# A change to a kernel

A Trainium2 kernel in raw Bass. Each change is traced through the code before it is run; then its result is given, and at the end why.

## The inputs

From the reference program:

~~~python
kernel_name = 'mk_conv_attn_hybrid_d2_conv_nchw384_r2_a39cf0'
~~~

The reference program's inputs, by name, type and shape:

~~~text
x: float32 [16, 192, 32, 32]
L0_conv_row_a_logit: float32 [16]
L0_conv_row_U: float32 [16, 8]
L0_conv_row_V: float32 [16, 8]
L0_conv_row_Win: float32 [16, 192]
L0_conv_row_bin: float32 [16]
L0_conv_row_Wg: float32 [16, 192]
L0_conv_row_bg: float32 [16]
L0_conv_row_Wout: float32 [192, 16]
L0_conv_row_bout: float32 [192]
L0_conv_row_Wskip: float32 [192, 192]
L0_conv_row_bskip: float32 [192]
L0_conv_col_a_logit: float32 [16]
L0_conv_col_U: float32 [16, 8]
L0_conv_col_V: float32 [16, 8]
L0_conv_col_Win: float32 [16, 192]
L0_conv_col_bin: float32 [16]
L0_conv_col_Wg: float32 [16, 192]
L0_conv_col_bg: float32 [16]
L0_conv_col_Wout: float32 [192, 16]
L0_conv_col_bout: float32 [192]
L0_conv_col_Wskip: float32 [192, 192]
L0_conv_col_bskip: float32 [192]
L0_conv_g1_w: float32 [32, 192]
L0_conv_g1_b: float32 [32]
L0_conv_g2_w: float32 [192, 32]
L0_conv_g2_b: float32 [192]
L0_conv_norm_w: float32 [192]
L0_conv_norm_b: float32 [192]
L1_attn_Wq: float32 [192, 192]
L1_attn_bq: float32 [192]
L1_attn_Wk: float32 [192, 192]
L1_attn_bk: float32 [192]
L1_attn_Wv: float32 [192, 192]
L1_attn_bv: float32 [192]
L1_attn_Wo: float32 [192, 192]
L1_attn_bo: float32 [192]
L1_ffn_gate_w: float32 [192, 4]
L1_ffn_gate_b: float32 [4]
L1_ffn_w1: float32 [4, 192, 768]
L1_ffn_b1: float32 [4, 768]
L1_ffn_w2: float32 [4, 768, 192]
L1_ffn_b2: float32 [4, 192]
~~~

## The kernel

This version passes the check below. Parts that the changes do not touch are left out, as marked.

~~~python
from contextlib import ExitStack
import concourse.bass as bass
from concourse import mybir
F32 = mybir.dt.float32
F16 = mybir.dt.float16
BF16 = mybir.dt.bfloat16
I32 = mybir.dt.int32
ALU = mybir.AluOpType
ACT = mybir.ActivationFunctionType
AX = mybir.AxisListType
B, C, GH, GW = 16, 192, 32, 32
T = GH * GW
NT = T // 128
NP = NT // 2
HC = C // 2
S = 16
KP, KC = 128 // S, GW // (128 // S)
HEADS, HD = 6, 32
HH = HEADS // 2
PAD = 16
QB = 93
NB = (T - 1) // QB
KW = QB + 2 * PAD
KS = KW + 1
QS = QB + 1
E, HID = 4, 768
HK = HID // 128
NH = 512
GROUP = C // 32
BS = 512
NSEL = 4
NSEL_END = 10
XRING = 4
CAP = B * T + BS
SLOT_ROW = 400
WROW = 6400
W_A, W_2H, W_2L, W_B2, W_B1 = 0, 3840, 4992, 6144, 6336
LINKS_0, LINKS_1, LINKS = 72, 67, 73
X_UP, W_UP, H_UP = 1024.0, 64.0, 8.0
NEG = -1e30
PER = dict(
    x_loaded=16, gn_channel=1, gn_mean=1, gn_spread=1, gn_var=1, gn_eps=1, gn_rstd=1, xg_ready=2, xs_ready=2,
    proj_done=1, tanh_done=1, gu_ready=2, gu_moved=16 * 2 * KP, scan_done=1, hs_copied=1, hs_rows_moved=16 * KP,
    hs_cols_moved=16 * KP, hs_permuted=1, hs_placed=16, xgT_done=NP, h1_read=NP, mixln_eps=1, mixln_rstd=1, h1_pre=1,
    h1_gelu=1, h1T_done=1, h1T_copied=1, mix_done=NP, mix_tanh=NP, mixed=NP,
    ln1_eps=1, ln1_rstd=1, ln1_mean=1, ln1_shift=1, xn1_ready=2, xn1T_done=1,
    win_act=1, win_dve=1, piece_done=18, piece_act=9, piece_dve=9,
    score_done=2 * NB, max_done=2 * NB, exp_done=2 * NB, pT_done=2 * NB, pT_copied=2 * NB, pv_done=NB,
    o_normed=NB, cls_weight=1, cls_exp=1, cls_coef=1, cls_spread=1, cls_ready=1, oT_done=6, oT_copied=6,
    wo_done=NP, x2_ready=NP, ln2_eps=2, ln2_rstd=2, xn2_ready=2, xn2T_done=2, xnT_ready=2,
# ... lines 51 to 53 left out
BLOCK = dict(ffn1_done=HK, gelu_done=HK, hh_ready=HK, hl_ready=HK, ffn2_chunk=HK, y_ready=1, added=16 * 4)
def window_view(t, offset, dims):
    base = t[:]
    return bass.AP(tensor=base.tensor, offset=base.offset + offset, ap=[[base.ap[0][0], dims[0]]] + dims[1:])
def hybrid_kernel(nc, x, proj_w, y_wa, y_wb, y_scale, eye, gavg, cavg, norm_w, norm_b, g1_wT, g1_b, g2_wT, bias_row,
# ... lines 59 to 61 left out
    with ctx:
        def sb(name, shape, dt=F32):
            return ctx.enter_context(nc.sbuf_tensor(name, shape, dt))
        def sem(name):
            return ctx.enter_context(nc.semaphore(name))
        EYE = sb("EYE", [128, 128])
        EYEB = sb("EYEB", [128, QS], BF16)
        GAVG = sb("GAVG", [HC, HC])
        MASKB = sb("MASKB", [128, 3, HH * KS], BF16)
        PROJ = sb("PROJ", [128, 2, 128])
        WY = sb("WY", [128, 2, C])
# ... lines 73 to 75 left out
        SCAN = sb("SCAN", [128, 2, 2 * KC - 1, 128])
        WQ, WK, WV, WO = (sb(n, [128, 2, C]) for n in ("WQ", "WK", "WV", "WO"))
        BQ, BQS, BK, BV = (sb(n, [HC, 2]) for n in ("BQ", "BQS", "BK", "BV"))
        ONES3 = sb("ONES3", [3, 128], BF16)
        ROWS3 = sb("ROWS3", [3, 6 * C], BF16)
        WB = sb("WB", [128, 2, WROW], F16)
        B1 = sb("B1", [128, E * HK])
        GATEW = sb("GATEW", [HC, 2, E])
        GB = sb("GB", [128, E])
        BEFORE, AFTER = sb("BEFORE", [128, E, E]), sb("AFTER", [128, E, E])
        MHALF = sb("MHALF", [128, 8])
        KON = sb("KON", [128, 68])
        THR_FULL, THR_ANY, JS = KON[:, 0:7], KON[:, 7:14], KON[:, 14:24]
        JROW = KON[:, 24:44].rearrange("p (j v) -> p j v", v=2)
        EROW, EBASE, SIDX, TOK, TRASH = (KON[:, a:b] for a, b in ((44, 48), (48, 52), (52, 56), (56, 64), (64, 68)))
        TRIB, ONESB = sb("TRIB", [128, 128], BF16), sb("ONESB", [128, 128], BF16)
        ONE4 = sb("ONE4", [128, E])
        ONE32 = sb("ONE32", [1, HD])
        SPARES = sb("SPARES", [1, 2])
        SPARE, PSPARE = SPARES[:, 0:1], SPARES[:, 1:2]
        XR = sb("XR", [HC, 2, T])
        XG = sb("XG", [128, 2, T])
        XS = sb("XS", [HC, 2, T])
        GST = sb("GST", [HC, 2, 2, 6])
        MV = sb("MV", [HC, 2, 2])
        GM, GD, GV, GR, GR1, GNB = (sb(n, [HC, 2]) for n in ("GM", "GD", "GV", "GR", "GR1", "GNB"))
        TGU = sb("TGU", [128, T])
        TG, GU = TGU[64:128, :], TGU[0:64, :]
        HST = TGU[0:S, :].rearrange("s (w h) -> s w h", w=GW)
        GUP = sb("GUP", [128, 2, KC, GW])
        HSP = sb("HSP", [128, 2, KC, GW])
        TST = sb("TST", [128, NT, 6])
        TMV = sb("TMV", [128, NT, 2])
        TV, TR, NMR = sb("TV", [128, NT]), sb("TR", [128, NT]), sb("NMR", [128, NT])
        GTST, GTMV = sb("GTST", [128, NT, 6]), sb("GTMV", [128, NT, 2])
        GTV, GTR = sb("GTV", [128, NT]), sb("GTR", [128, NT])
        H1 = sb("H1", [128, NT, 32])
        H1T = sb("H1T", [128, 2, 128])
        TM = sb("TM", [128, 2 * C])
        EM = sb("EM", [128, 2 * C])
        X1 = sb("X1", [128, NT, C])
        XN = sb("XN", [128, NT, C])
        X2 = sb("X2", [128, NT, C])
        HST2 = XN[0:S].rearrange("s a b -> s (a b)")[:, 0:T]
        XW = sb("XW", [128, 2, NB, KS])
        QT = sb("QT", [128, 2, NB, QS])
        KBD = sb("KBD", [128, 2, NB, HH, KS])
        VW = sb("VW", [KS, NB, C])
        NMX = sb("NMX", [QS, NB, 2, HH])
        DEN = sb("DEN", [QS, NB, 2, HH])
        RDEN = sb("RDEN", [QS, NB, 2, HH])
        PSPT = sb("PSPT", [128, 2 * HH * (KS + QS)])
        PS = PSPT[:, 0:2 * HH * KS].rearrange("p (a h k) -> p a h k", a=2, h=HH)
        PT = PSPT[0:KS, 2 * HH * KS:].rearrange("p (a h q) -> p a h q", a=2, h=HH)
        XNT = PSPT[0:HC, 0:2 * NH].rearrange("p (j t) -> p j t", j=2)
        OS = XW[:].rearrange("p a b k -> p (a b k)")[:, 0:NB * C].rearrange("p (b c) -> p b c", b=NB)
        OT = QT[:].rearrange("p a b q -> p (a b q)")[:, 0:2 * T].rearrange("p (a t) -> p a t", a=2)
        CM = sb("CM", [1, HEADS])
        CW = sb("CW", [1, NB, HEADS])
        CSUM = sb("CSUM", [1, HEADS])
        OC, OC1 = sb("OC", [HC, 2, NB]), sb("OC1", [HC, 2])
        XROW = sb("XROW", [128, NT, SLOT_ROW], F16)
        XROWF = XROW[:].rearrange("p t r -> p (t r)").bitcast(F32).rearrange("p (t r) -> p t r", t=NT)
        GATE = XROWF[:, :, C:C + E]
        ROWTOK = XROW[:].rearrange("p t r -> p (t r)").bitcast(I32).rearrange("p (t r) -> p t r", t=NT)[:, :, C + E]
        XT = sb("XT", [128, XRING, 3, BS], F16)
        META = sb("META", [128, XRING, 4, 8])
        METAH = META[:].rearrange("p r q c -> p (r q c)").bitcast(F16).rearrange("p (r q c) -> p r q c", r=XRING, q=4)
        METAI = META[:].rearrange("p r q c -> p (r q c)").bitcast(I32).rearrange("p (r q c) -> p r q c", r=XRING, q=4)
        Y = sb("Y", [128, 2, 4, C])
        YG, YP = sb("YG", [128, 2, 4]), sb("YP", [128, 4, E])
        SC = sb("SC", [128, NT, E])
        SE = sb("SE", [128, NT, E])
        SM = sb("SM", [128, NT])
        CMPA, CMPB = sb("CMPA", [128, NT, E, E]), sb("CMPB", [128, NT, E, E])
        WIN = sb("WIN", [128, NT, E])
        WINB = sb("WINB", [128, NT, E], BF16)
        SLOT = sb("SLOT", [128, NT, E])
        SMAX, SSUM = sb("SMAX", [128, NT]), sb("SSUM", [128, NT])
        IDX = sb("IDX", [128, 2, NT], I32)
        TOKF = sb("TOKF", [128, NT])
        FILL, DONE = sb("FILL", [128, E]), sb("DONE", [128, E])
        PEND, FULL, FSUM, FEX = (sb(n, [128, E]) for n in ("PEND", "FULL", "FSUM", "FEX"))
        FCMP = sb("FCMP", [128, E, 7])
        AFTERJ = sb("AFTERJ", [128, NSEL_END, E + 1])
        PICK = sb("PICK", [128, NSEL_END, E])
        VAL = sb("VAL", [128, 3, E])
        PVAL = sb("PVAL", [128, NSEL_END, 3, E])
        PSEL = sb("PSEL", [128, NSEL_END, 3])
        SCHED = sb("SCHED", [128, NSEL_END, 2], I32)
        JVAL = sb("JVAL", [128, NSEL_END, 2])
        ENDS = sb("ENDS", [128, E], I32)
        LIMIT = sb("LIMIT", [128, NSEL_END])
        VALID, TOKT = sb("VALID", [128, 4], I32), sb("TOKT", [128, 2, 4], I32)
        HF = sb("HF", [128, 2, NH])
        HHI = sb("HHI", [128, 2, NH], F16)
        HLO = sb("HLO", [128, 2, NH], F16)
        PSUM = ctx.enter_context(nc.psum_tensor("PSUM", [128, 8, 512], F32))
        with ExitStack() as setup:
            def ssem(name):
                return setup.enter_context(nc.semaphore(name))
# ... lines 177 to 179 left out
            Y_A, Y_B = XN[0:113, 0:2, 0:C], XN[0:113, 2:4, 0:C]
            YSC = SM[0:113, 0:1]
            NW, NBI, CAVG = GM[:], GD[:], XN[0:HC, 4, 0:HC]
            G1W = X1[0:HC, 0, 0:64].rearrange("p (j o) -> p j o", j=2)
            G1N = X1[0:HC, 1, 0:64].rearrange("p (j o) -> p j o", j=2)
            NBB = X1[0:HC, 2:4, 0:128]
            G1B = XN[0:1, 5, 0:32]
            ONE1 = XN[0:1, 5, 32:160]
            PW = OS[0:2 * S, :, :].rearrange("p a b -> p (a b)")[:, 0:32 * 32].rearrange("p (k s) -> p k s", k=32)
            MIR = XG[0:2 * S, :, :].rearrange("p a b -> p (a b)")[:, 0:63 * 32].rearrange("p (k s) -> p k s", k=63)
            SV = GUP[0:S, 0, 0, 0:2 * S]
            SU = GUP[0:S, 0, 1, 0:2 * S]
            SA = GUP[0:2 * S, 0, 2, 0:1]
            SIG = GUP[0:2 * S, 0, 2, 1:2]
            DIA = GUP[0:2 * S, 0, 3, 0:2 * S]
            AT = GUP[0:2 * S, 1, 0, 0:2 * S]
            ROW = XR[0:1, 0:2, :].rearrange("p a b -> p (a b)")[:, 0:6 * C]
            ROWR = XS[0:1, 0:2, :].rearrange("p a b -> p (a b)")[:, 0:6 * C]
            ROWP = QT[0:1, :, :, :].rearrange("p a b c -> p (a b c)")[:, 0:9 * C].bitcast(BF16)
            with nc.Block() as block:
# ... lines 200 to 209 left out
                def _(sp):
# ... lines 211 to 217 left out
                    for kind in range(2):
                        for i in range(KP):
                            first = kind * S * 63 * 32 + kind * S + (31 - 24 - i) * 32
                            src = bass.AP(tensor=powers.tensor, offset=powers.offset + first,
                                          ap=[[63 * 32, S], [32, (2 * KC - 1) * KP], [1, S]])
                            sp.dma_start(SCAN[S * i:S * i + S, kind, :, :].rearrange("p d (k s) -> p (d k) s", k=KP),
# ... lines 224 to 230 left out
                    def link(ins):
                        n_dve[0] += 1
                        ins.then_inc(dve_step, 1)
                        dve.wait_ge(dve_step, n_dve[0])
# ... lines 235 to 306 left out
                def _(act):
                    act.wait_ge(loaded, 16 * len(small))
                    act.activation(SIG, SA, ACT.Tanh, scale=0.5).then_inc(act_step, 1)
# ... lines 310 to 340 left out
        def at(name, i, k):
            return i * PER[name] + k
        def first(i):
            return isinstance(i, int) and i == 0
        def last(i):
            return isinstance(i, int) and i == B - 1
        def second(i):
            return isinstance(i, int) and i == 1
        def blocks_of(i):
            return 1 if second(i) else NSEL_END if isinstance(i, int) and i == B else NSEL
        def block_number(i, j):
            return 0 if second(i) else i * NSEL + (j - 7)
        def upto(name, i, j, k=0):
            per = BLOCK[name]
            return k if second(i) else i * (NSEL * per) + ((j - 7) * per + k)
        def xslot(i, j):
            return 0 if second(i) else (j + 1) % XRING
        def wslot(i, j):
            return 0 if second(i) else (j + 1) % 2
        def x_uses(i, j):
            return 1 if second(i) else i + (-1 + (j + 1) // XRING)
        def w_uses(i, j):
            return 1 if second(i) else i * 2 + (-3 + (j + 1) // 2)
        def bank(n):
            return PSUM[:, n, :]
        def empty(n):
            for _ in range(n):
                yield
        def finish(works):
            works = list(works)
            while works:
                works = [work for work in works if next(work, works) is not works]
        def step(works, times=1):
            for _ in range(times):
                for work in works:
                    next(work, None)
        STEPS_AHEAD = 2
        STEPS = [(1, n % 2) if n < 17 else (2, 1) for n in range(NSEL * HK)] + [(1, 1)]
        def windows(copy, j, part, give):
            if part == 0:
                copy(XW[0:HC, j, 1:NB - 1, 0:KW],
                     window_view(PSUM, j * T + QB - PAD + 1, [HC, [QB, NB - 2], [1, KW]]))
                return
            copy(XW[0:HC, j, 0, PAD - 1:KW], window_view(PSUM, j * T, [HC, [1, KW - PAD + 1]]))
            last = (NB - 1) * QB - PAD + 1
            copy(XW[0:HC, j, NB - 1, 0:T - last], window_view(PSUM, j * T + last, [HC, [1, T - last]]))
            copy(XW[0:HC, j, :, KW], window_view(PSUM, j * T, [HC, [0, NB]])).then_inc(give, 1)
        SPANS = [(0, 4), (4, 8), (8, NB)]
        PIECES = 18
# ... lines 390 to 423 left out
        O_COL = HH * QS
        X2_FREE = ["x2a_free", "x2b_free"]
        WO_BANK = [3, 2, 4, 5]
        OSPANS = [(5, 8), (8, NB)]
        def oT_piece(n):
            return (n // 2, OSPANS[n % 2], n) if n < 4 else (n - 4, (0, OSPANS[0][0]), n - 4)
        def evacuate_oT(eng, n, i):
            oh, (b0, b1), at_bank = oT_piece(n)
            eng.wait_ge(s["oT_done"], at("oT_done", i, n + 1))
            src = bank(at_bank)[0:HC, 0:(b1 - b0) * QS].rearrange("p (b q) -> p b q", q=QS)
            dst = OT[0:HC, oh, 1 + b0 * QB:1 + b1 * QB].rearrange("p (b q) -> p b q", q=QB)
            if eng is act_engine:
                eng.activation(dst, src[:, :, 1:QS], ACT.Identity, bias=BV[:, oh:oh + 1])
                last = eng.copy(OC[:, oh, b0:b1], src[:, :, 0])
            else:
                eng.tensor_scalar(dst, src[:, :, 1:QS], BV[:, oh:oh + 1], None, ALU.add)
                last = eng.tensor_copy(OC[:, oh, b0:b1], src[:, :, 0])
            last.then_inc(s["oT_copied"], 1)
        PIECE = 768
        PIECES_W = [(e, n) for e in range(E) for n in range(5)]
        STAGE = [HF[:].rearrange("p a b -> p (a b)")[:, 0:PIECE], Y[:, 0].rearrange("p a b -> p (a b)")]
        weights_loaded, weights_split = [sem("weights_loaded0"), sem("weights_loaded1")], sem("weights_split")
        weights_stored = sem("weights_stored")
        def wb_f32(ws):
            return WB[:, ws, :].bitcast(F32)
        block = ctx.enter_context(nc.Block())
        @block.sync
        def _(sp):
# ... lines 452 to 465 left out
            def tokens(i, j):
                if j >= NSEL:
                    sp.wait_ge(f["ffn1_done"], upto("ffn1_done", i, j - XRING, HK))
                    sp.wait_ge(f["added"], upto("added", i, j - XRING, 16 * 4))
                row = sp.value_load(SCHED[0:1, j, 0:1], min_val=0, max_val=E * CAP - BS)
                k = xslot(i, j)
                sp.dma_start_transpose(XT[:, k, :, :], slots[bass.ds(row, BS), 0:2 * C]).then_inc(x_loaded[k], 16)
                sp.dma_start(METAI[:, k, :, 0:5],
                             slots[bass.ds(row, BS), 2 * C:2 * C + 10].bitcast(I32).rearrange("(q p) c -> p q c", p=128)
                             ).then_inc(x_loaded[k], 16)
            def expert(i, j):
                if j >= 2:
                    sp.wait_ge(f["ffn2_chunk"], upto("ffn2_chunk", i, j - 2, HK))
                sp.sem_inc(w_chosen, 1)
                row = sp.value_load(SCHED[0:1, j, 1:2], min_val=0, max_val=(E - 1) * 128)
                k = wslot(i, j)
                sp.dma_start(WB[:, k, :].bitcast(I32), weights[bass.ds(row, 128), :]).then_inc(w_loaded[k], 16)
            def selected(i):
                if second(i):
                    sp.wait_ge(weights_stored, 16 * E)
                sp.wait_ge(s["scattered"], at("scattered", i, 0))
                sp.wait_ge(s["sched_ready"], at("sched_ready", i, 0))
                if isinstance(i, int) and i == B:
                    sp.wait_ge(ends_cleared, 16 * E)
                for j in range(min(blocks_of(i), 2)):
                    expert(i, j)
                for j in range(min(blocks_of(i), XRING)):
                    tokens(i, j)
            def clear_ends():
                sp.wait_ge(s["sched_ready"], at("sched_ready", B, 0))
                zeros = X1[:].rearrange("p a b -> p (a b)").bitcast(I32)[:, 0:4 * (SLOT_ROW // 2)]
                for e in range(E):
                    row = sp.value_load(ENDS[0:1, e:e + 1], min_val=0, max_val=E * CAP - BS)
                    sp.dma_start(slots[bass.ds(row, BS), :].bitcast(I32).rearrange("(q p) c -> p q c", p=128),
                                 zeros.rearrange("p (q c) -> p q c", q=4)).then_inc(ends_cleared, 16)
            state_moves(0)
            state_moves(1)
            selected(1)
            state_moves(2)
            for i in range(2, B - 1):
                selected(i)
                state_moves(i + 1)
                expert(i, 2)
                expert(i, 3)
            selected(B - 1)
            expert(B - 1, 2)
            expert(B - 1, 3)
            clear_ends()
            selected(B)
            for j in range(2, NSEL_END):
                expert(B, j)
                if j + 2 >= XRING and j + 2 < NSEL_END:
                    tokens(B, j + 2)
        @block.gpsimd
        def _(pool):
            def rstd(i, dst, src, width, wait, give, k=1):
                pool.wait_ge(s[wait], at(wait, i, k))
                pool.tensor_tensor(dst, src, MHALF[0:dst.shape[0], 0:width], ALU.pow).then_inc(s[give], 1)
            def token_rstd(i, half):
                tiles = slice(4 * half, 4 * half + 4)
                rstd(i, TR[:, tiles], TV[:, tiles], 4, "ln2_eps", "ln2_rstd", 2 - half)
            def conv_states(i):
                rstd(i, GTR[:], GTV[:], NT, "mixln_eps", "mixln_rstd")
                pool.wait_ge(s["hs_rows_moved"], at("hs_rows_moved", i, 16 * KP))
                if not first(i):
                    pool.wait_ge(s["xn2T_done"], at("xn2T_done", i, 0))
                pool.tensor_tensor(PSPARE, PSPARE, PSPARE, ALU.mult)
                pool.tensor_copy(HST2.rearrange("s (h w) -> s h w", h=GH), HST.rearrange("s w h -> s h w")
                                 ).then_inc(s["hs_permuted"], 1)
            def conv_tokens(i):
                rstd(i, TR[:], TV[:], NT, "ln1_eps", "ln1_rstd")
                pool.wait_ge(s["ln1_rstd"], at("ln1_rstd", i, 1))
                pool.wait_ge(s["ln1_mean"], at("ln1_mean", i, 1))
                pool.tensor_tensor(NMR[:], NMR[:], TR[:], ALU.mult).then_inc(s["ln1_shift"], 1)
            def scatter(i):
                if not second(i):
                    pool.wait_ge(f["added"], upto("added", i, 0))
                pool.wait_ge(s["slots_ready"], at("slots_ready", i, 0))
                pool.sem_inc(moves_begun, 1)
                for k in range(2):
                    for t in range(NT):
                        pool.indirect_dma_start(
                            slots[:, :].bitcast(I32), bass.IndirectOffsetOnAxis(IDX[:, k, t:t + 1], 0),
                            XROW[:, t, :].bitcast(I32), None,
                            bounds_check=E * CAP - 1, oob_is_err=False).then_inc(s["scattered"], 16)
            def add(i, j, last_blocks=False):
                for half in range(2):
                    pool.wait_ge(s[X2_FREE[half]], at(X2_FREE[half], i, 1))
                if not second(i):
                    pool.wait_ge(f["added"], upto("added", i, j))
                pool.wait_ge(f["y_ready"], upto("y_ready", i, j, 1))
                pool.sem_inc(moves_begun, 1)
                for q in range(4):
                    row = TOKT[:, j % 2, q:q + 1] if last_blocks else METAI[:, xslot(i, j), q, E:E + 1]
                    pool.indirect_dma_start(
                        out[:, :], bass.IndirectOffsetOnAxis(row, 0), Y[:, wslot(i, j), q, :], None,
                        bounds_check=B * T + BS - 1, oob_is_err=True, compute_op=ALU.add).then_inc(f["added"], 16)
            def image(i):
                if not first(i):
                    scatter(i)
                if not last(i):
                    rstd(i + 1, GR[:], GV[:], 2, "gn_eps", "gn_rstd")
                token_rstd(i, 1)
                token_rstd(i, 0)
                if not last(i):
                    conv_states(i + 1)
                if not first(i):
                    add(i, 0)
                if not last(i):
                    conv_tokens(i + 1)
                if not first(i):
                    for j in range(1, blocks_of(i)):
                        add(i, j)
            rstd(0, GR[:], GV[:], 2, "gn_eps", "gn_rstd")
            conv_states(0)
            conv_tokens(0)
            image(0)
            image(1)
            for i in range(2, B - 1):
                image(i)
            image(B - 1)
            scatter(B)
            for j in range(NSEL_END):
                add(B, j, last_blocks=True)
            pool.wait_ge(f["added"], upto("added", B, NSEL_END))
        @block.scalar
        def _(act):
            def load(i):
                if not first(i):
                    act.wait_ge(s["xs_ready"], at("xs_ready", i, 0))
                act.dma_start(XR[:], x[bass.ds(i, 1)].rearrange("o p j t -> (o p) j t")).then_inc(s["x_loaded"], 16)
            def states_tanh(i):
                act.wait_ge(s["proj_done"], at("proj_done", i, 1))
                act.activation(TG.rearrange("p (a b) -> p a b", a=2), PSUM[64:128, 0:2, :], ACT.Tanh, scale=0.5
                               ).then_inc(s["tanh_done"], 1)
            def conv(i):
                yield from empty(5)
                act.wait_ge(s["scan_done"], at("scan_done", i, 1))
                act.activation(HSP[:].rearrange("p a b c -> p (a b c)"), PSUM[:, 3, 0:2 * KC * GW], ACT.Copy
                               ).then_inc(s["hs_copied"], 1)
                yield
                yield from empty(2)
                act.wait_ge(s["h1_pre"], at("h1_pre", i, 1))
                act.activation(H1[:], H1[:], ACT.Gelu).then_inc(s["h1_gelu"], 1)
                yield
                act.wait_ge(s["h1T_done"], at("h1T_done", i, 1))
# ... lines 612 to 640 left out
            def gelu(i, j, k):
                act.wait_ge(f["ffn1_done"], upto("ffn1_done", i, j, k + 1))
                if not second(i) or k >= 2:
                    act.wait_ge(f["hl_ready"], upto("hl_ready", i, j, k - 1))
                bias = wb_f32(wslot(i, j))[:, W_B1 // 2 + k:W_B1 // 2 + k + 1]
                act.activation(HF[:, k % 2, :], PSUM[:, 4 + k % 2, :], ACT.Gelu, scale=1 / (X_UP * W_UP),
                               bias=bias).then_inc(f["gelu_done"], 1)
            def store(i, half):
                act.wait_ge(s["x2_ready"], at("x2_ready", i, 4 - 2 * half))
                tiles = slice(NT // 2 * half, NT // 2 * (half + 1))
                rows = out[bass.ds(i * T, T), :].rearrange("(p t) c -> p t c", t=NT)
                act.dma_start(rows[:, tiles, :], X2[:, tiles, :]).then_inc(s[X2_FREE[half]], 16)
            def turned_tokens(i, half):
                act.wait_ge(s["xn2T_done"], at("xn2T_done", i, 2 - half))
                act.activation(XNT, PSUM[0:HC, 2 * half:2 * half + 2, :], ACT.Copy).then_inc(s["xnT_ready"], 1)
            def route_exp(i):
                act.wait_ge(s["route_shift"], at("route_shift", i, 0))
                act.activation(SE[:], SC[:], ACT.Exp).then_inc(s["route_exp"], 1)
            def attention(i):
                if not last(i):
                    load(i + 1)
                if not first(i):
                    route_exp(i)
                for b in range(NB):
                    for n in (2 * b, 2 * b + 1):
                        act.wait_ge(s["max_done"], at("max_done", i, n + 1))
                        if n >= 2:
                            act.wait_ge(s["pT_done"], at("pT_done", i, n - 1))
# ... lines 669 to 676 left out
                act.activation(CW[:], CW[:], ACT.Exp).then_inc(s["cls_exp"], 1)
                if not last(i):
                    states_tanh(i + 1)
                turned_tokens(i, 1)
                store(i, 1)
            def rest(i):
                yield from empty(2)
                evacuate_oT(act, 4, i)
                yield
                yield from empty(4)
                store(i, 0)
                yield
                yield
                turned_tokens(i, 0)
                yield
            def experts(i, *side):
                step(side, STEPS_AHEAD)
                for n in range(blocks_of(i) * HK):
                    gelu(i, *divmod(n, HK))
                    step(side, sum(STEPS[n % len(STEPS)]))
                finish(side)
            def load_weights(n):
                e, p = PIECES_W[n]
                src = (w1[:, (e * 3 + p) * PIECE:(e * 3 + p + 1) * PIECE] if p < 3 else
                       w2[:, e * HK * C + (p - 3) * 3 * C:e * HK * C + (p - 2) * 3 * C])
                if n >= 2:
                    act.wait_ge(weights_split, n - 1)
                act.dma_start(STAGE[n % 2][:, 0:src.shape[1]], src).then_inc(weights_loaded[n % 2], 16)
            def store_weights(e):
                act.wait_ge(weights_split, 5 * (e + 1))
                act.dma_start(weights[e * 128:(e + 1) * 128, :], WB[:, e % 2, :].bitcast(I32)).then_inc(weights_stored, 16)
# ... lines 708 to 711 left out
            for n, _ in enumerate(conv(0)):
                m = n // 2 + 2
                if n % 2 == 1 and m < len(PIECES_W):
                    if m % 5 == 1 and m > 5:
                        store_weights(m // 5 - 1)
                    load_weights(m)
# ... lines 718 to 733 left out
        def _(dve):
            def link(ins):
                links[0] += 1
                ins.then_inc(dve_link, 1)
                dve.wait_ge(dve_link, link_base[0] + links[0])
            def aggregate(tiles, tst, tmv, tv, eps, eps_sem):
                dve.memset(SPARE, 0.0)
                for t in range(*tiles):
                    last = dve.bn_aggr(tmv[:, t, :], tst[:, t, :])
                link(last)
                dve.tensor_scalar(tv[:, slice(*tiles)], tmv[:, slice(*tiles), 1], eps, None, ALU.add
                                  ).then_inc(s[eps_sem], 1)
            def norm_stats(src, tiles, eps, eps_sem):
                for t in range(*tiles):
                    last = dve.bn_stats(TST[:, t, :], src[:, t, :])
                link(last)
                aggregate(tiles, TST, TMV, TV, eps, eps_sem)
            def norm_tokens(src, tiles):
                for t in tiles:
                    last = dve.tensor_scalar(XN[:, t, 0:C], src[:, t, :], TMV[:, t, 0:1], TR[:, t:t + 1],
                                             ALU.subtract, ALU.mult)
                return last
            def norm_channels(i):
                dve.wait_ge(s["x_loaded"], at("x_loaded", i, 16))
                for j in range(2):
                    for h in range(2):
                        last = dve.bn_stats(GST[:, j, h, :], XR[:, j, 512 * h:512 * h + 512])
                link(last)
                dve.memset(SPARE, 0.0)
                for j in range(2):
                    last = dve.bn_aggr(MV[:, j, :], GST[:, j, :, :].rearrange("p a b -> p (a b)"))
                last.then_inc(s["gn_channel"], 1)
            def norm_spread(i):
                dve.wait_ge(s["gn_channel"], at("gn_channel", i, 1))
                dve.wait_ge(s["gn_mean"], at("gn_mean", i, 1))
                link(dve.tensor_copy(GM[:], PSUM[0:HC, 3, 0:2]))
                link(dve.tensor_tensor(GD[:], MV[:, :, 0], GM[:], ALU.subtract))
                link(dve.tensor_tensor(GD[:], GD[:], GD[:], ALU.mult))
                dve.tensor_tensor(GD[:], GD[:], MV[:, :, 1], ALU.add).then_inc(s["gn_spread"], 1)
            def norm_variance(i):
                dve.wait_ge(s["gn_var"], at("gn_var", i, 1))
                dve.tensor_scalar(GV[:], PSUM[0:HC, 3, 2:4], 1e-5, None, ALU.add).then_inc(s["gn_eps"], 1)
            def norm_image(i):
                dve.wait_ge(s["gn_rstd"], at("gn_rstd", i, 1))
                if not first(i):
                    dve.wait_ge(s["mix_done"], at("mix_done", i, 0))
                for j in range(2):
                    dve.tensor_scalar(XG[0:HC, j, :], XR[:, j, :], GM[:, j:j + 1], GR[:, j:j + 1], ALU.subtract,
                                      ALU.mult).then_inc(s["xg_ready"], 1)
            def add_image(i):
                link(dve.scalar_tensor_tensor(GNB[:], GM[:], -1.0, GR[:], ALU.mult, ALU.mult))
                link(dve.tensor_scalar(GR1[:], GR[:], 1.0, None, ALU.add))
                for j in range(2):
                    dve.tensor_scalar(XS[0:HC, j, :], XR[:, j, :], GR1[:, j:j + 1], GNB[:, j:j + 1], ALU.mult,
                                      ALU.add).then_inc(s["xs_ready"], 1)
# ... lines 789 to 844 left out
            def split(i, j, k):
                dve.wait_ge(f["gelu_done"], upto("gelu_done", i, j, k + 1))
                if not second(i) or k >= 2:
                    dve.wait_ge(f["ffn2_chunk"], upto("ffn2_chunk", i, j, k - 1))
                dve.tensor_scalar(HHI[:, k % 2, :], HF[:, k % 2, :], H_UP, None, ALU.mult
                                  ).then_inc(f["hh_ready"], 1)
                dve.wait_ge(f["hh_ready"], upto("hh_ready", i, j, k + 1))
                dve.scalar_tensor_tensor(HLO[:, k % 2, :], HF[:, k % 2, :], H_UP, HHI[:, k % 2, :], ALU.mult,
                                         ALU.subtract).then_inc(f["hl_ready"], 1)
            def block_gates(i, j):
                dve.wait_ge(x_loaded[xslot(i, j)], 32 * x_uses(i, j))
                link(dve.tensor_tensor(YP[:], META[:, xslot(i, j), :, 0:E],
                                       PICK[:, j, :].unsqueeze(1).broadcast_to((128, 4, E)), ALU.mult))
                link(dve.tensor_reduce(YG[:, wslot(i, j), :], YP[:], AX.X, ALU.add))
            def block_rows(j):
                if j >= 2:
                    dve.wait_ge(f["added"], upto("added", B, j - 2, 16 * 4))
                dve.tensor_scalar(VALID[:], SIDX, LIMIT[:, j:j + 1], None, ALU.is_lt)
                link(dve.tensor_copy(TOKT[:, j % 2, :], TRASH))
                link(dve.copy_predicated(TOKT[:, j % 2, :], VALID[:], METAI[:, xslot(B, j), :, E]))
            def block_out(i, j):
                dve.wait_ge(f["ffn2_chunk"], upto("ffn2_chunk", i, j, HK))
                if j >= 2:
                    dve.wait_ge(f["added"], upto("added", i, j - 2, 16 * 4))
                ws = wslot(i, j)
                dve.tensor_tensor(Y[:, ws, :, :].rearrange("p (a b) c -> p a b c", a=2),
                                  PSUM[:, 6:8, 0:2 * C].rearrange("p a (b c) -> p a b c", b=2),
                                  YG[:, ws, :].rearrange("p (a b) -> p a b", a=2).unsqueeze(3).broadcast_to(
                                      (128, 2, 2, C)), ALU.mult).then_inc(f["y_ready"], 1)
            def attention(i):
                before, following = not first(i), not last(i)
                def copy_turned(n):
                    dve.wait_ge(s["pT_done"], at("pT_done", i, n + 1))
                    dve.tensor_copy(PT[:, n % 2, :, :], PSUM[0:KS, 2 + n % 2, 0:HH * QS].rearrange(
                        "p (h q) -> p h q", h=HH)).then_inc(s["pT_copied"], 1)
                def normalize(b):
                    dve.wait_ge(s["exp_done"], at("exp_done", i, 2 * b + 2))
                    link(dve.reciprocal(RDEN[:, b, :, :], DEN[:, b, :, :]))
                    dve.wait_ge(s["pv_done"], at("pv_done", i, b + 1))
                    dve.tensor_tensor(OS[0:QS, b, :].rearrange("p (h d) -> p h d", h=HEADS),
                                      PSUM[0:QS, 2, O_COL:O_COL + C].rearrange("p (h d) -> p h d", h=HEADS),
                                      RDEN[:, b, :, :].rearrange("p a h -> p (a h)").unsqueeze(2).broadcast_to(
                                          (QS, HEADS, HD)), ALU.mult).then_inc(s["o_normed"], 1)
                for b in range(NB + 1):
                    if following and b == 3:
                        norm_spread(i + 1)
                    if b < NB:
                        for n in (2 * b, 2 * b + 1):
                            dve.wait_ge(s["score_done"], at("score_done", i, n + 1))
                            dve.tensor_reduce(NMX[:, b, n % 2, :],
                                              PSUM[0:QS, n % 2, 0:HH * KS].rearrange("p (h k) -> p h k", h=HH),
                                              AX.X, ALU.max, negate=True).then_inc(s["max_done"], 1)
                    if following and b == 3:
                        norm_variance(i + 1)
                    if b >= 1:
                        copy_turned(2 * b - 2)
                        copy_turned(2 * b - 1)
                        normalize(b - 1)
                    if before and b == 0:
                        gates(i)
                    if before and b == 2:
                        positions(i)
                        schedule(i)
                    if following and b == 1:
                        norm_channels(i + 1)
                    if following and b == 7:
                        norm_image(i + 1)
                    if following and b == 8:
                        add_image(i + 1)
                for n in (1, 3):
# ... lines 915 to 937 left out
            def add_attention(i, tp):
                pair = slice(2 * tp, 2 * tp + 2)
                k = (tp + 2) % 4
                dve.wait_ge(s["wo_done"], at("wo_done", i, k + 1))
                dve.tensor_tensor(X2[:, pair, :].rearrange("p a b -> p (a b)"),
                                  X1[:, pair, :].rearrange("p a b -> p (a b)"),
                                  PSUM[:, WO_BANK[tp], 0:2 * C], ALU.add).then_inc(s["x2_ready"], 1)
            def token_rows(i, half):
                tiles = slice(4 * half, 4 * half + 4)
                dve.wait_ge(s["xn2_ready"], at("xn2_ready", i, 2 - half))
                if half == 1 and not first(i):
                    dve.wait_ge(s["scattered"], at("scattered", i, 0))
                link(dve.tensor_scalar(XROW[:, tiles, 0:C], XN[:, tiles, 0:C], X_UP, None, ALU.mult))
                dve.scalar_tensor_tensor(XROW[:, tiles, C:2 * C], XN[:, tiles, 0:C], X_UP, XROW[:, tiles, 0:C],
                                         ALU.mult, ALU.subtract)
            def route(i, half):
                tiles = slice(4 * half, 4 * half + 4)
                dve.wait_ge(s["route_done"], at("route_done", i, 2 - half))
                gb = GB[:].unsqueeze(1).broadcast_to((128, 4, E))
                link(dve.tensor_tensor(SC[:, tiles], PSUM[:, 2, 0:4 * E].rearrange("p (t e) -> p t e", t=4), gb,
                                       ALU.add))
                link(dve.tensor_reduce(SM[:, tiles], SC[:, tiles], AX.X, ALU.max))
                sm = SM[:, tiles].unsqueeze(2).broadcast_to((128, 4, E))
                dve.tensor_tensor(SC[:, tiles], SC[:, tiles], sm, ALU.subtract).then_inc(s["route_shift"], 1)
# ... lines 962 to 996 left out
            def schedule(i, last_blocks=False):
                n, thr = blocks_of(i), THR_ANY if last_blocks else THR_FULL
                v = 3 if last_blocks else 2
                dve.wait_ge(s["slots_ready"], at("slots_ready", i, 0))
# ... lines 1001 to 1053 left out
            def experts(i, *side):
                step(side, STEPS_AHEAD)
                for n in range(blocks_of(i) * HK):
                    j, k = divmod(n, HK)
                    if n > 1 and k == 1 and j:
                        block_out(i, j - 1)
                    if k == 2:
                        block_gates(i, j)
                        if isinstance(i, int) and i == B:
                            block_rows(j)
                    split(i, j, k)
                    step(side, sum(STEPS[n % len(STEPS)]))
                block_out(i, blocks_of(i) - 1)
                finish(side)
            def split_weights(n):
                e, p = PIECES_W[n]
                if p == 0 and e >= 2:
                    dve.wait_ge(weights_stored, 16 * (e - 1))
                dve.wait_ge(weights_loaded[n % 2], 16 * (n // 2 + 1))
# ... lines 1073 to 1076 left out
                last = dve.tensor_scalar(hi, src, W_UP, None, ALU.mult)
                if low is not None:
                    link(last)
                    last = dve.scalar_tensor_tensor(WB[:, e % 2, low:low + width], src, W_UP, hi, ALU.mult, ALU.subtract)
# ... lines 1081 to 1084 left out
            def links_from(base):
                made = links[0]
                links[0], link_base[0] = 0, base
                return made
# ... lines 1089 to 1094 left out
            for n, _ in enumerate(conv(0)):
                if n % 2 == 0 and n // 2 < len(PIECES_W):
                    split_weights(n // 2)
            attention(0)
# ... lines 1099 to 1117 left out
        def _(pe):
            def group_mean(i):
                pe.wait_ge(s["gn_channel"], at("gn_channel", i, 1))
                pe.matmul(PSUM[0:HC, 3, 0:2], GAVG[:], MV[:, :, 0], start=True, stop=True).then_inc(s["gn_mean"], 1)
            def group_variance(i):
                pe.wait_ge(s["gn_spread"], at("gn_spread", i, 1))
                pe.matmul(PSUM[0:HC, 3, 2:4], GAVG[:], GD[:], start=True, stop=True).then_inc(s["gn_var"], 1)
            def project_states(i):
                pe.wait_ge(s["xg_ready"], at("xg_ready", i, 2))
                for half in range(2):
                    for j in range(2):
                        mm = pe.matmul(bank(half), PROJ[:, j, :], XG[:, j, half * 512:(half + 1) * 512],
                                       start=(j == 0), stop=(j == 1))
                mm.then_inc(s["proj_done"], 1)
            def conv(i):
# ... lines 1133 to 1172 left out
                for tp in range(NP):
                    if tp:
                        pe.wait_ge(s["mixed"], at("mixed", i, tp))
                    if tp == 1 and not first(i):
                        pe.wait_ge(s["route_shift"], at("route_shift", i, 0))
                    pe.matmul(PSUM[:, 0, 0:2 * C], ONES3[:], ROWS3[:, 0:C].unsqueeze(1).broadcast_to((3, 2, C)),
# ... lines 1179 to 1210 left out
            def project(i, n):
# ... lines 1212 to 1215 left out
                if n < 12:
                    W = WQ if n < 6 else WK
# ... lines 1218 to 1220 left out
                    for j in range(2):
                        mm = pe.matmul(PSUM[0:HC, n % 4, 0:width], W[:, j, oh * HC:(oh + 1) * HC],
                                       XW[:, j, b0:b1, keys], start=(j == 0), stop=(j == 1))
                    if n < 6 and n % 3 == 2:
                        for j in range(2):
                            mm = pe.matmul(PSUM[0:HC, n % 4, 400:401], W[:, j, oh * HC:(oh + 1) * HC],
# ... lines 1227 to 1233 left out
            def ffn1(i, j, k):
                xs, ws = xslot(i, j), wslot(i, j)
                if k == 0:
                    pe.wait_ge(x_loaded[xs], 32 * x_uses(i, j))
                    pe.wait_ge(w_loaded[ws], 16 * w_uses(i, j))
                if not second(i) or k >= 2:
                    pe.wait_ge(f["gelu_done"], upto("gelu_done", i, j, k - 1))
                dst = bank(4 + k % 2)
                for n, chunk in enumerate((0, 0, 1, 2, 1)):
                    w = W_A + n * HID + k * 128
                    mm = pe.matmul(dst, WB[:, ws, w:w + 128], XT[:, xs, chunk, :], start=(n == 0), stop=(n == 4))
                mm.then_inc(f["ffn1_done"], 1)
            def ffn2(i, j, k):
                ws = wslot(i, j)
                if k == 0 and not second(i):
                    pe.wait_ge(f["y_ready"], upto("y_ready", i, j))
                pe.wait_ge(f["hh_ready"], upto("hh_ready", i, j, k + 1))
                pe.wait_ge(f["hl_ready"], upto("hl_ready", i, j, k + 1))
                w2h = WB[:, ws, W_2H + k * C:W_2H + (k + 1) * C]
                w2l = WB[:, ws, W_2L + k * C:W_2L + (k + 1) * C]
                for q in range(4):
                    dst = PSUM[:, 6 + q // 2, (q % 2) * C:(q % 2 + 1) * C]
                    tok = slice(q * 128, (q + 1) * 128)
                    if k == 0 and q % 2 == 0:
                        b2 = WB[0:3, ws, W_B2:W_B2 + C].bitcast(BF16)
                        pe.matmul(PSUM[:, 6 + q // 2, 0:2 * C], ONES3[:], b2.unsqueeze(1).broadcast_to((3, 2, C)),
# ... lines 1260 to 1264 left out
            def prefix(i):
                pe.wait_ge(s["winners"], at("winners", i, 0))
                flat = WINB[:].rearrange("p t e -> p (t e)")
                pe.matmul(PSUM[:, 4, 0:NT * E], TRIB[:], flat, start=True, stop=False, skip_group_check=True)
                for d in range(1, NT + 1):
                    mm = pe.matmul(PSUM[:, 4, d * E:(NT + 1) * E], ONESB[:], flat[:, 0:(NT + 1 - d) * E], start=False,
                                   stop=(d == NT), skip_group_check=True)
                mm.then_inc(s["prefix_done"], 1)
            def keep_busy(n, at_bank=5):
                for _ in range(n):
                    pe.matmul(PSUM[:, at_bank, 0:HH * KS], ONESB[:], MASKB[:, 1, :], start=True, stop=True)
            def attention(i):
                before, following = not first(i), not last(i)
                pe.wait_ge(s["piece_act"], at("piece_act", i, PIECES // 2))
                pe.wait_ge(s["piece_dve"], at("piece_dve", i, PIECES // 2))
                def scores(n):
                    b, oh = n // 2, n % 2
                    if n >= 2:
                        pe.wait_ge(s["exp_done"], at("exp_done", i, n - 1))
                    pe.matmul(PSUM[0:QS, n % 2, 0:HH * KS], QT[:, oh, b, :],
                              KBD[:, oh, b, :, :].rearrange("p h k -> p (h k)"), start=True, stop=False)
                    v = 0 if b == 0 else 2 if b == NB - 1 else 1
                    pe.matmul(PSUM[0:QS, n % 2, 0:HH * KS], EYEB[:], MASKB[:, v, :], start=False, stop=True
                              ).then_inc(s["score_done"], 1)
                def turn(n):
                    pe.wait_ge(s["exp_done"], at("exp_done", i, n + 1))
                    if n >= 2:
                        pe.wait_ge(s["pT_copied"], at("pT_copied", i, n - 1))
                        pe.wait_ge(s["o_normed"], at("o_normed", i, n // 2))
                    for h in range(HH):
                        mm = pe.transpose(PSUM[0:KS, 2 + n % 2, h * QS:(h + 1) * QS], PS[0:QS, n % 2, h, :],
                                          EYE[0:QS, 0:QS])
                    mm.then_inc(s["pT_done"], 1)
                def values(n):
                    b, oh = n // 2, n % 2
                    pe.wait_ge(s["pT_copied"], at("pT_copied", i, n + 1))
                    for h in range(HH):
                        c = oh * HC + h * HD
                        mm = pe.matmul(PSUM[0:QS, 2, O_COL + c:O_COL + c + HD], PT[:, n % 2, h, :],
                                       VW[:, b, c:c + HD], start=True, stop=True)
                    if oh == 1:
                        mm.then_inc(s["pv_done"], 1)
                for b in range(NB + 1):
                    if b < NB:
                        scores(2 * b)
                        scores(2 * b + 1)
                    if following and b == 3:
                        group_variance(i + 1)
                    if b >= 1:
                        turn(2 * b - 2)
                        if following and b == 3:
                            pe.wait_ge(s["gn_eps"], at("gn_eps", i + 1, 1))
                        turn(2 * b - 1)
                    if b >= 1:
                        keep_busy(8 if b == 1 else 2)
                        values(2 * b - 2)
                        values(2 * b - 1)
                    if before and b == 2:
                        prefix(i)
                    if following and b == 2:
                        group_mean(i + 1)
                pe.wait_ge(s["pT_copied"], at("pT_copied", i, 2 * NB))
# ... lines 1327 to 1340 left out
            def turn_output(n):
                oh, (b0, b1), at_bank = oT_piece(n)
                for b in range(b0, b1):
                    mm = pe.transpose(PSUM[0:HC, at_bank, (b - b0) * QS:(b - b0 + 1) * QS],
                                      OS[0:QS, b, oh * HC:(oh + 1) * HC], EYE[0:QS, 0:QS])
                mm.then_inc(s["oT_done"], 1)
            def output(i, tp):
                for t in range(2):
                    c = (2 * tp + t) * 128
                    dst = PSUM[:, WO_BANK[tp], t * C:(t + 1) * C]
                    for j in range(2):
                        mm = pe.matmul(dst, OT[:, j, c:c + 128], WO[:, j, :], start=(j == 0), stop=(j == 1))
                mm.then_inc(s["wo_done"], 1)
            def turn_tokens(i, half):
                pe.wait_ge(s["xn2_ready"], at("xn2_ready", i, 2 - half))
                for j in range(2):
                    for t in range(4):
                        mm = pe.transpose(PSUM[0:HC, 2 * half + j, t * 128:(t + 1) * 128],
                                          XN[:, 4 * half + t, j * HC:(j + 1) * HC], EYE[:])
                mm.then_inc(s["xn2T_done"], 1)
            def router(i, half):
                pe.wait_ge(s["xnT_ready"], at("xnT_ready", i, 2 - half))
                for t in range(4):
                    for j in range(2):
                        mm = pe.matmul(PSUM[:, 2, t * E:(t + 1) * E], XNT[:, j, t * 128:(t + 1) * 128], GATEW[:, j, :],
                                       start=(j == 0), stop=(j == 1))
                mm.then_inc(s["route_done"], 1)
            def rest(i):
                yield from empty(2)
                keep_busy(8, 3)
                if not last(i):
                    pe.wait_ge(s["gu_ready"], at("gu_ready", i + 1, 2))
                pe.wait_ge(s["route_shift"], at("route_shift", i, 1))
# ... lines 1374 to 1389 left out
                yield from empty(3)
                if not last(i):
                    pe.wait_ge(s["h1_read"], at("h1_read", i + 1, NP))
                turn_tokens(i, 0)
# ... lines 1394 to 1397 left out
            def experts(i, *side):
                step(side, STEPS_AHEAD)
                chunks = blocks_of(i) * HK
                for n in range(chunks + 1):
                    a, b = STEPS[n % len(STEPS)] if n < chunks else (1, 1)
                    if n < chunks:
                        ffn1(i, *divmod(n, HK))
                    step(side, a)
                    if n >= 1:
                        ffn2(i, *divmod(n - 1, HK))
                    step(side, b)
                finish(side)
# ... lines 1410 to 1423 left out
def kernel(**inputs):
# ... lines 1425 to 1431 left out
    def halves(w):
        return np.ascontiguousarray(w.reshape(2, HC, -1).transpose(1, 0, 2))
    def vec(v):
        return np.ascontiguousarray(v.reshape(2, HC).T)
# ... lines 1436 to 1447 left out
    R = r["U"].shape[1]
# ... lines 1449 to 1478 left out
    ins = dict(
# ... lines 1480 to 1493 left out
        gate_b=np.ascontiguousarray(np.tile(a["L1_ffn_gate_b"][None], (128, 1))),
        before=np.ascontiguousarray(np.broadcast_to(np.tril(np.ones((E, E), f), -1), (128, E, E))),
        after=np.ascontiguousarray(np.broadcast_to(np.triu(np.ones((E, E), f), 1), (128, E, E))),
    )
    nc = bacc.Bacc("TRN2", target_bir_lowering=False, num_devices=1)
    aps = {k: nc.dram_tensor("in_" + k, v.shape, mybir.dt.from_np(v.dtype), kind="ExternalInput").ap()
           for k, v in ins.items()}
    out = nc.dram_tensor("out_dram", (B * T + BS, C), F32, kind="ExternalOutput").ap()
    slots = nc.dram_tensor("slots", (E * CAP, SLOT_ROW), F16, kind="Internal").ap()
    weights = nc.dram_tensor("weights", (E * 128, WROW // 2), I32, kind="Internal").ap()
    powers = nc.dram_tensor("powers", (2 * S, 63, 2 * S), F32, kind="Internal").ap()
# ... lines 1505 to 1509 left out
~~~

## The check

Each version is built for the chip and then run in the instruction-level simulator with its race detector on. The run must end, and the outputs must be finite and agree with the reference within bounds. A version can fail by a data race, a semaphore race, a deadlock, NaN or inf, wrong values, a read of memory that it has not written, or a refusal by the build. The simulator fills memory that was never written with NaN and refuses most reads of bytes that still belong to an earlier tile.

## Change 1, to the kernel above

~~~diff
--- before.py
+++ after.py
@@ -544,6 +544,11 @@
                 pool.sem_inc(moves_begun, 1)
                 for k in range(2):
                     for t in range(NT):
+                        m = k * NT + t
+                        if i < B and m:
+                            pool.wait_ge(s["max_done"], at("max_done", i, 6 + m))
+                        if i < B - 1 and m == 4:
+                            rstd(i + 1, GR[:], GV[:], 2, "gn_eps", "gn_rstd")
                         pool.indirect_dma_start(
                             slots[:, :].bitcast(I32), bass.IndirectOffsetOnAxis(IDX[:, k, t:t + 1], 0),
                             XROW[:, t, :].bitcast(I32), None,
@@ -556,6 +561,10 @@
                 pool.wait_ge(f["y_ready"], upto("y_ready", i, j, 1))
                 pool.sem_inc(moves_begun, 1)
                 for q in range(4):
+                    if q and j + 1 < blocks_of(i):
+                        pool.wait_ge(f["ffn1_done"], upto("ffn1_done", i, j + 1, 2 + q))
+                    elif q and i < B - 1:
+                        pool.wait_ge(s["max_done"], at("max_done", i + 1, q))
                     row = TOKT[:, j % 2, q:q + 1] if last_blocks else METAI[:, xslot(i, j), q, E:E + 1]
                     pool.indirect_dma_start(
                         out[:, :], bass.IndirectOffsetOnAxis(row, 0), Y[:, wslot(i, j), q, :], None,
@@ -563,7 +572,7 @@
             def image(i):
                 if not first(i):
                     scatter(i)
-                if not last(i):
+                if first(i):
                     rstd(i + 1, GR[:], GV[:], 2, "gn_eps", "gn_rstd")
                 token_rstd(i, 1)
                 token_rstd(i, 0)
~~~

### Trace

1. Hunks in order.
 - Hunk 1, `scatter`: before indirect DMA m = k*NT+t (m = 1..15, i < B), Pool waits on `max_done` at 6+m. At m = 4 with i < B-1 it runs `rstd(i + 1, GR[:], GV[:], 2, "gn_eps", "gn_rstd")`.
 - Hunk 2, `add`: before DMA q = 1..3, Pool waits on `ffn1_done` of block j+1 at 2+q, or, for the last block with i < B-1, on `max_done` of image i+1 at q.
 - Hunk 3, `image`: the old `rstd` call for GR is kept for image 0 only. No new buffer or PSUM bank appears.

2. Constants: T = 1024, QB = 93, so NB = 1023 // 93 = 11 and `max_done` counts 2*11 = 22 per image. NT = 8 gives 16 scatters. B = 16, NSEL = 4. `blocks_of(1)` is 1, since `return 1 if second(i)` comes first.

3. Hunk 1: can the scatter waits be met? They ask for 22i+7 (m = 1), 22i+14 (m = 8) and 22i+21 (m = 15), all within image i's 22. DVE raises `max_done` twice per b, so m = 15 is met at b = 10. `positions(i)` runs at b == 2, after 6 maxima, and is the evident source of `slots_ready` (its lines are left out). In the printed attention code, the DVE waits between b = 3 and b = 10 reach Pool only through `gn_rstd`, in `norm_image(i + 1)` at b == 7.

4. Does the moved `rstd` arrive before b == 7? At m = 4 Pool needs `max_done` 22i+10, met at b = 4. `gn_eps` of i+1 comes from `norm_variance(i + 1)` at b == 3. Both precede the DVE wait, so there is no cycle. The operands are unchanged: GR and GV in SBUF, with MHALF. `gn_rstd` is raised once each for images 0 and 1 by the old calls, then for 2..15 by scatters 1..14, so no image is counted twice. `norm_variance` cannot overwrite GV early, since DVE passed the previous `gn_rstd` wait first.

5. Hunk 2, `ffn1_done` arm, middle image i = 5, j = 1: the waits name block 2, counts 3, 4 and 5. `block_out(i, 3)` needs `added` of block 1, and `block_out(i, 2)` that of block 0. Block 2's ffn1 therefore does not itself need block 1's additions. For i = B, `tokens(B, 4)` waits for `added` of block 0, which needs ffn1 of block 1; its tokens and weights are issued before that by `selected(B)`. At the far end, add(B, 9) takes neither arm. These counts close, apart from what the side generators do.

6. Hunk 2, `max_done` arm: where does the last block's `add` stand in Pool's program? For i = 2..14 the last block is j = 3, called after `conv_tokens(i + 1)`. Image 1 is different, having only block 0. In `image(1)` the order is `add(i, 0)`, then `conv_tokens(i + 1)`, then `for j in range(1, blocks_of(i))`, which is empty.

7. Run `add(1, 0)`. At q = 0 the DMA is issued. At q = 1, `j + 1 < blocks_of(i)` is 1 < 1, false; `i < B - 1` is 1 < 15, true. Pool executes `pool.wait_ge(s["max_done"], at("max_done", i + 1, q))`, that is 2*22+1 = 45. Images 0 and 1 together supply only 44, so the first maximum of attention(2) is required.

8. What does attention(2) need? DVE's reduction waits for `score_done` of image 2. PE's attention(2) first waits for `piece_act` and `piece_dve` of image 2, the projections of its normalised windows. That normalisation uses TR and NMR. For image 2 those come from `conv_tokens(2)`: `rstd(i, TR[:], TV[:], NT, "ln1_eps", "ln1_rstd")` and the multiply that raises `ln1_shift`. The waiting line for `ln1_shift` lies in partly omitted code, but both have only this Pool function as their printed source.

9. Can `conv_tokens(2)` run while Pool waits? It is later in the same Pool program, and the sequencer stands at the explicit wait. So Pool needs maximum 45, the maximum needs image 2's pieces, the pieces need `ln1_rstd` and `ln1_shift` of image 2, and those stand behind Pool's wait. This cycle does not depend on the schedule. The old code had no wait at that place beyond `y_ready`, `added` and X2_FREE.

10. Remaining place: for i = 2..14, `add(i, 0)` now also holds `conv_tokens(i + 1)` until `ffn1_done` of block 1 reaches 5. Whether a side generator waits on `ln1_rstd` before chunk 10 lies in omitted lines of `conv` and `rest`; that is left open.

11. Hunk 3: for image 0, `first(0)` keeps the old call; image 15 had none before and scatter(15) adds none. No fault here.

12. Weighing: the scatter waits and the moved `rstd` hold. The cycle at `add(1, 0)`, q = 1, is met on every schedule, before any output could be compared. The forecast is a hang in image 1: Pool waits for a maximum of image 2 whose normalisation Pool itself has yet to compute.

Verdict before the run: it deadlocks (chance of passing: 3 in 100).

### Result

The version deadlocked.

~~~text
DeadlockException: Deadlock detected!
simulate(): machine quiescent with 61 timeline(s) still parked — deadlock:
  core 0 I-11422: parked on SemWait { wait: SyncWait { sync_type: semaphore, id: 143, ant_name: Some("i_xn1T_done"), wait_mode: sem_ge_imm, wait_value: Some(3), wait_reg: None }, receive_overhead_ns: 7 }
  core 0 I-21623: parked on SemWait { wait: SyncWait { sync_type: semaphore, id: 142, ant_name: Some("i_xn1_ready"), wait_mode: sem_ge_imm, wait_value: Some(5), wait_reg: None }, receive_overhead_ns: 29 }
[cut]
~~~

## Trying a fix

Steps 7 to 9 found it. The cut message shows `xn1_ready` awaited at 5 and `xn1T_done` at 3: image 2, at 2 and 1 per image. Only image 1's last-block arm precedes `conv_tokens`; a repair can exempt it and keep the others.

~~~diff
--- before.py
+++ after.py
@@ -564,5 +564,5 @@
                     if q and j + 1 < blocks_of(i):
                         pool.wait_ge(f["ffn1_done"], upto("ffn1_done", i, j + 1, 2 + q))
-                    elif q and i < B - 1:
+                    elif q and not second(i) and i < B - 1:
                         pool.wait_ge(s["max_done"], at("max_done", i + 1, q))
                     row = TOKT[:, j % 2, q:q + 1] if last_blocks else METAI[:, xslot(i, j), q, E:E + 1]
~~~

Image 1 now issues its four additions without waiting for maximum 45, so Pool reaches `conv_tokens(2)`. For images 2 to 14 the same arm stands after `conv_tokens`, so it can close. The risk is step 10's: `add(i, 0)` holds `conv_tokens(i + 1)` until chunk 10 of ffn1, by which point PE has taken 17 side steps. The length of `conv` suggests that its token transposes come later, but those lines are left out. Chance of passing: 83 in 100.

The patched version passed the check.

The pass confirms that the cycle in image 1 is gone and that step 10's doubt does not end in a hang here; the patched version was not run on a chip. The patch cures the fault and adds no order. It gives up the spacing of image 1's four additions, which again follow one another without a wait between them. Images 2 to 14 keep theirs, and no other printed place needs mending.

## Why change 1 failed

The rule comes from the code: explicit waits stand in Pool's program order, so a wait there may ask only for work that needs nothing later in the same program. Before the change, `add(i, 0)`, the one call of `add` that stands before `conv_tokens(i + 1)`, waited only on work that can finish without it; the kernel before the change passes the check. A chip would hang too; the Trainium skill's page "Debugging Trainium Hangs" lists unsatisfiable semaphore waits as a cause.

The trace in hindsight. The forecast was right. Step 7 decided it, and steps 8 and 9 closed the cycle. Step 8 rested partly on left-out lines for the path from the normalised tokens to the pieces; the parked waits of image 2 support it. The doubt left open in step 10 is settled for this check by the patched version: it keeps the `ffn1_done` waits for images 2 to 14 and still ends. The same pass supports steps 3 to 5, since the scatter waits and the moved `rstd` also remain.

To carry over. When a wait on the next image's progress is added inside a shared helper, run the helper for the image whose block count differs from the others, and check that the same engine has already issued what that progress needs.
